# A change to a kernel

A Trainium2 kernel in raw Bass. Each change is traced through the code before it is run; then its result is given, and at the end why.

## The inputs

From the reference program:

~~~python
kernel_name = 'mk_xattn_ffn_d4_seqx_r8_6072d8'
~~~

The reference program's inputs, by name, type and shape:

~~~text
x: float32 [4, 512, 128]
ctx_1024: float32 [4, 32, 128]
mask_B_ik0: int32 [4]
mask_Bx1xSxS2_bk1: bool [4, 1, 512, 32]
L0_xattn_Wq: float32 [128, 512]
L0_xattn_Wk: float32 [128, 512]
L0_xattn_Wv: float32 [128, 512]
L0_xattn_Wo: float32 [512, 128]
L0_xattn_bo: float32 [128]
L0_ffn_gate_w: float32 [8, 128]
L0_ffn_gate_b: float32 [8]
L0_ffn_expert_bias: float32 [8]
L0_ffn_w1: float32 [8, 128, 512]
L0_ffn_b1: float32 [8, 512]
L0_ffn_w2: float32 [8, 512, 128]
L0_ffn_b2: float32 [8, 128]
L1_xattn_Wq: float32 [128, 128]
L1_xattn_Wk: float32 [128, 128]
L1_xattn_Wv: float32 [128, 128]
L1_xattn_Wo: float32 [128, 128]
L1_ffn_gate: float32 [128, 16]
L1_ffn_W1: float32 [16, 128, 256]
L1_ffn_b1: float32 [16, 256]
L1_ffn_W2: float32 [16, 256, 128]
L1_ffn_b2: float32 [16, 128]
L2_xattn_Wq: float32 [128, 128]
L2_xattn_bq: float32 [128]
L2_xattn_Wk: float32 [128, 128]
L2_xattn_bk: float32 [128]
L2_xattn_Wv: float32 [128, 128]
L2_xattn_bv: float32 [128]
L2_xattn_Wo: float32 [128, 128]
L2_xattn_bo: float32 [128]
L2_ffn_fast_b: float32 [16, 16]
L2_ffn_w_fc: float32 [512, 128]
L2_ffn_w_proj: float32 [128, 512]
L2_ffn_u: float32 [512, 16]
L2_ffn_v: float32 [16, 128]
L2_ffn_gate: float32 []
L3_xattn_Wq: float32 [128, 128]
L3_xattn_Wk: float32 [128, 128]
L3_xattn_Wv: float32 [128, 128]
L3_xattn_Wo: float32 [128, 128]
L3_ffn_signatures_raw: float32 [64, 128]
L3_ffn_knot_values: float32 [8]
L3_ffn_temperature: float32 [1]
L3_ffn_compress_w1: float32 [128, 32]
L3_ffn_compress_b1: float32 [32]
L3_ffn_compress_w2: float32 [32, 2]
L3_ffn_compress_b2: float32 [2]
L3_ffn_spline_w1: float32 [64, 2, 16]
L3_ffn_spline_b1: float32 [64, 16]
L3_ffn_spline_w2: float32 [64, 16, 1]
L3_ffn_spline_b2: float32 [64, 1]
L3_ffn_directions: float32 [64, 128]
L3_ffn_norm_gamma: float32 [128]
L3_ffn_norm_beta: float32 [128]
L3_ffn_output_scale: float32 [1]
~~~

## The kernel

This version passes the check below. Parts that the changes do not touch are left out, as marked.

~~~python
from contextlib import ExitStack
import concourse.bass as bass
from concourse import mybir
F32 = mybir.dt.float32
F32R = mybir.dt.float32r
U8 = mybir.dt.uint8
I32 = mybir.dt.int32
ALU = mybir.AluOpType
ACT = mybir.ActivationFunctionType
AX_X = mybir.AxisListType.X
P = 128
B, S, D = 4, 512, 128
W = S // P
# ... lines 14 to 23 left out
KNOTS = 8
CL, TPC = 8, 8
NT = CL * TPC
T = B * W
# ... lines 28 to 33 left out
GRID = 16
TAB = 4 * GRID + 1 + D
COMP = 32
def build(nc, A, out):
    ctx = ExitStack()
    with ctx:
        def sb(name, cols, parts=P, dt=F32):
            return ctx.enter_context(nc.sbuf_tensor(name, [parts, cols], dt))
        def sem(name):
            return ctx.enter_context(nc.semaphore(name))
# ... lines 44 to 46 left out
        bank = [ctx.enter_context(nc.psum_tensor(f"bank{i}", [P, 512], F32)) for i in range(8)]
# ... lines 48 to 54 left out
        mhalf = sb("mhalf", 2 * W)
# ... lines 56 to 85 left out
        aB = {2: VW0, 4: VW0, 6: sb("aB6", B * 512)}
# ... lines 87 to 98 left out
        xnT_all = sb("xnT_all", B * S)
# ... lines 100 to 120 left out
        count = sb("count", 16)
# ... lines 122 to 134 left out
        wall = sb("wall", 2 * 4096)
# ... lines 136 to 152 left out
        raw = sb("raw", NT)
        sgq = sb("sgq", 2 * NT)
        rhs7 = sb("rhs7", CL + NT)
        csum = sb("csum", 2 * CL)
        cw1 = sb("cw1", COMP)
        cb1 = sb("cb1", 1, parts=COMP)
        cw2 = sb("cw2", 2, parts=COMP)
        cb2 = sb("cb2", 2)
        table = sb("table", TAB, parts=NT)
        knots = sb("knots", KNOTS)
        dknots = sb("dknots", KNOTS)
        temp = sb("temp", 2)
        oscale = sb("oscale", 1)
        gamma, beta = sb("gamma", P), sb("beta", P)
        sc7 = aB[4][:, 0:T * NT]
        c7 = sb("c7", 8 * T * 8)
        part7 = xnT_all[:, 0:2 * (KNOTS - 1) * T * 8]
        idx7 = sb("idx7", T * 8, dt=I32)
        st7, mv7, ve7, rs7, nm7 = sb("st7", T * 6), sb("mv7", T * 2), sb("ve7", T), sb("rs7", T), sb("nm7", T)
        sel7 = wall[:, 0:T * NT]
        one7 = wall[:, T * NT:2 * T * NT]
        oneT7 = eT[0:NT, 0:2 * S]
        h7 = e_sb[0:COMP, 0:2 * S]
        comp7 = sb("comp7", T * 2)
        par7 = kB[:, 0:T * (TAB - D)]
        g7, g7b = (kB[:, T * (TAB - D) + i * T * GRID:T * (TAB - D) + (i + 1) * T * GRID] for i in range(2))
        mag7 = sb("mag7", T)
        y7 = h_sb[:, 0:B * S]
        xb7 = h_sb[:, B * S:2 * B * S]
# ... lines 182 to 188 left out
        s_c7 = sem("s_c7")
# ... lines 190 to 194 left out
        s_var = sem("s_var")
        s_rstd = sem("s_rstd")
# ... lines 197 to 206 left out
        s_pw = sem("s_pw")
        s_bo = sem("s_bo")
        s_lg = sem("s_lg")
        s_cs = sem("s_cs")
# ... lines 211 to 218 left out
        s_on = sem("s_on")
# ... lines 220 to 222 left out
        s_res = sem("s_res")
# ... lines 224 to 252 left out
        s_gad = sem("s_gad")
        s_h5, s_r5, s_q5 = sem("s_h5"), sem("s_r5"), sem("s_q5")
        s_sc, s_hc7, s_hg7, s_cp7, s_cb7, s_th7 = (sem(n) for n in (
            "s_sc", "s_hc7", "s_hg7", "s_cp7", "s_cb7", "s_th7"))
        s_sg, s_ex, s_oh, s_ohP, s_ohT, s_tb, s_par, s_yd, s_o7 = (sem(n) for n in (
            "s_sg", "s_ex", "s_oh", "s_ohP", "s_ohT", "s_tb", "s_par", "s_yd", "s_o7"))
# ... lines 259 to 273 stand in the diff
        att_before = {2: 0, 4: 4, 6: 8}
        moe_before = {1: 0, 3: 4}
        tile_before = {1: 0, 3: SLOT_TILES[1]}
        gather_before = {1: 0, 3: 16 * T * TOPK[1]}
        landed = {1: 16 * W * TOPK[1], 3: 16 * W * (TOPK[1] + TOPK[3])}
        def norm_no(l, b):
            return 4 * l + b
# ... lines 281 to 283 left out
        rowbuf = nc.dram_tensor("rowbuf", (NR * P, D), F32, kind="Internal").ap()
        loads = {}
        block = ctx.enter_context(nc.Block())
        @block.sync
        def _(sp):
            def load(s, dst, src):
                sp.dma_start(dst, src).then_inc(s, 16)
                loads[s.name] = loads.get(s.name, 0) + 16
# ... lines 292 to 346 left out
            sp.wait_ge(s_set, 8)
# ... lines 348 to 357 left out
            def tile_load(at, u):
                sp.dma_start(tile_of(xs, u), rowbuf[bass.ds(at * P, P)]).then_inc(s_xs[u // GT], 16)
            def tile_store(at, u):
                sp.dma_start(rowbuf[bass.ds(at * P, P)], tile_of(ys, u)).then_inc(s_ys[u // GT], 16)
            for l in MOE:
                E, C = MOE[l]
                tb = tile_before[l]
                if l == 1:
                    load(s_wall, wall[:, 0:E * C * P].rearrange("p (e f) -> p e f", e=E), A[f"w1_{l}"].rearrange("e p f -> p e f"))
                    load(s_wall, wall[:, WHALF:WHALF + E * C * P].rearrange("p (e f) -> p e f", e=E), A[f"w2_{l}"].rearrange("e p f -> p e f"))
                    sp.wait_ge(s_pp, 8)
                else:
                    load(s_wall, wall[:, 0:E * C * P].rearrange("p (e f) -> p e f", e=E), A[f"w1_{l}"].rearrange("e p f -> p e f"))
                    load(s_wall, wall[:, WHALF:WHALF + E * C * P].rearrange("p (e f) -> p e f", e=E), A[f"w2_{l}"].rearrange("e p f -> p e f"))
# ... lines 372 to 375 left out
                sp.wait_ge(s_es, 1 if l == 1 else 2)
                now = tiles_of(0)
                sp.wait_ge(s_sc_x, gather_before[l] + 16 * T * TOPK[l])
                for u in range(BODY):
                    tile_load(now[u], u)
                for i in range(1, SLOT_TILES[l] // BODY):
                    after = tiles_of(i)
                    for u in range(BODY):
                        sp.wait_ge(s_xt, tb + (i - 1) * BODY + u + 1)
                        tile_load(after[u], u)
                        sp.wait_ge(s_yb, tb + (i - 1) * BODY + u + 1)
                        tile_store(now[u], u)
                    now = after
# ... lines 389 to 396 stand in the diff
        @block.gpsimd
        def _(pool):
            nc.gpsimd.memset(mhalf[:, :], -0.5).then_inc(s_set, 1)
            nc.gpsimd.memset(onerow[:, :], 1.0).then_inc(s_set, 1)
            nc.gpsimd.memset(ones[:, :], 1.0).then_inc(s_res, 1)
            nc.gpsimd.memset(vZ[:, :], 0.0).then_inc(s_set, 1)
# ... lines 403 to 408 left out
            pool.wait_ge(s_res, 1)
            def power(n):
                pool.wait_ge(s_var, n + 1)
# ... lines 412 to 414 left out
                nc.gpsimd.tensor_tensor(rstd[:, :], veps[:, :], mhalf[:, 0:W], ALU.pow).then_inc(s_pw, 1)
                pool.wait_ge(s_pw, n + 1)
                nc.gpsimd.tensor_tensor(nmr[:, :], nmr[:, :], rstd[:, :], ALU.mult).then_inc(s_rstd, 1)
            def scatter(l, b, part):
                pool.wait_ge(s_slot, (b + 1) if l == 1 else B + b + 1)
                if b == 0 and part == 0:
                    pool.wait_ge(s_zero[l], loads[s_zero[l].name])
# ... lines 422 to 434 left out
            def add_bo(b):
                pool.wait_ge(s_xn, norm_no(4, b) + 1)
                nc.gpsimd.tensor_tensor(tile_of(x, b, S).rearrange("p (w f) -> p w f", w=W),
                                        tile_of(x, b, S).rearrange("p (w f) -> p w f", w=W),
                                        bo4[:, :].unsqueeze(1).to_broadcast([P, W, D]), ALU.add).then_inc(s_bo, 1)
# ... lines 440 to 482 left out
            def subtract(t):
# ... lines 484 to 487 left out
                nc.gpsimd.tensor_tensor(tile_of(e_sb, t % 2, 512).rearrange("p (h j) -> p h j", h=H),
                                        tile_of(s_sb, t % 2, 512).rearrange("p (h j) -> p h j", h=H),
                                        mx[:, (t % 2) * H:(t % 2 + 1) * H].unsqueeze(2).to_broadcast([P, H, SK]), ALU.subtract).then_inc(s_sub, 1)
            for n in range(24, 27):
                power(n)
            for t in range(T):
                subtract(t)
# ... lines 495 to 497 left out
                    power(28 + (t - 9) // W)
            power(30)
            power(31)
            pool.wait_ge(s_c7, loads["s_c7"])
            for b in range(B):
                pool.wait_ge(s_res, 21)
# ... lines 504 to 516 stand in the diff
            def bn(n, src):
                for w in range(W):
                    v.bn_stats(stats[:, w * 6:w * 6 + 6], src(w))
                dve.drain()
                if n:
                    dve.wait_ge(s_rstd, n)
# ... lines 523 to 525 left out
                v.tensor_scalar_add(veps[:, :], mv[:, 1:2 * W:2], EPS).then_inc(s_var, 1)
            def stats_of(n, b):
                dve.drain()
                bn(n, lambda w: tile_of(x, b * W + w))
            def normed(n, b, dst=None):
                dve.wait_ge(s_rstd, n + 1)
                if n:
                    dve.wait_ge(s_xT, n)
                for w in range(W):
                    i = v.tensor_scalar(tile_of(xn if dst is None else dst, w), tile_of(x, b * W + w), mv[:, 2 * w:2 * w + 1],
                                        rstd[:, w:w + 1], ALU.subtract, ALU.mult)
                i.then_inc(s_xn, 1)
# ... lines 538 to 540 left out
            def add_y(layer, b):
                k = res_before[layer]
                dve.wait_ge(s_y, b + (k + 1))
                if layer == 4:
                    dve.wait_ge(s_bo, b + 1)
                y = o_ps[b % 2] if layer == 5 else y_ps
                v.tensor_tensor(tile_of(x, b, S), tile_of(x, b, S), y[:, :], ALU.add).then_inc(s_res, 1)
# ... lines 548 to 571 left out
            dve.wait_ge(s_c0, loads["s_c0"])
            v.tensor_tensor(hcT[:, :].rearrange("p (b j) -> p b j", b=B), ctxT[:, :].rearrange("p (b j) -> p b j", b=B),
                            peT[:, :].unsqueeze(1).to_broadcast([P, B, SK]), ALU.add)
            v.tensor_copy(ctxR[:, :].rearrange("p (b r j) -> p b r j", b=B, r=HC),
                          ctxT[:, :].rearrange("p (b j) -> p b j", b=B).unsqueeze(2).to_broadcast([P, B, HC, SK])).then_inc(s_hc, 1)
# ... lines 577 to 583 left out
            def prepare(l, stage):
                i_l = AL.index(l)
                if stage == 0:
                    if l == 2:
                        dve.wait_ge(s_ca, loads["s_ca"])
# ... lines 589 to 599 left out
                elif stage <= B:
                    b = stage - 1
                    v.tensor_tensor(kB[:, b * 512:(b + 1) * 512].rearrange("p (h j) -> p h j", h=H),
                                    kT[:, b * SK:(b + 1) * SK].unsqueeze(1).to_broadcast([P, H, SK]),
                                    mask16[:, :].unsqueeze(2).to_broadcast([P, H, SK]), ALU.mult).then_inc(s_kB, 1)
                else:
# ... lines 606 to 610 left out
                    v.tensor_copy(vb[:, :, HC * DH:VC], mask4[:, :].unsqueeze(1).to_broadcast([P, B * 4, HC])).then_inc(s_vB, 1)
# ... lines 612 to 621 left out
            def ternary(wt, s0, parts):
# ... lines 623 to 628 left out
                v.tensor_tensor(ab[:, :], ab[:, :], t5[:, :], ALU.subtract).then_inc(s_pv, 1)
            def prepare5(stage):
                if stage == 0:
                    dve.wait_ge(s_c5, loads["s_c5"])
# ... lines 633 to 646 left out
                else:
                    dve.wait_ge(s_pp, 12)
                    v.scalar_tensor_tensor(wfcT[:, :], bank[1][:, :], gate5[:, 0:1], wfcT[:, :], ALU.mult, ALU.add).then_inc(s_pv, 1)
            def prepare7(stage):
# ... lines 651 to 653 left out
                dve.wait_ge(s_c7, loads["s_c7"])
# ... lines 655 to 682 left out
            wide = [P, 32, KW]
# ... lines 684 to 698 left out
            def first_largest(one, vals, n, tiles=T):
                w_ = [P, tiles, n]
                most, largest = gred[:, 0:tiles], gred[:, tiles:2 * tiles]
                v.tensor_reduce(most, vals, AX_X, ALU.max)
                dve.drain()
                v.tensor_tensor(one, vals, most.unsqueeze(2).to_broadcast(w_), ALU.is_equal)
                dve.drain()
                v.tensor_tensor(one, one, desc[:, 16 - n:16].unsqueeze(1).to_broadcast(w_), ALU.mult)
                dve.drain()
                v.tensor_reduce(largest, one, AX_X, ALU.max)
                dve.drain()
                v.tensor_tensor(one, one, largest.unsqueeze(2).to_broadcast(w_), ALU.is_equal)
                dve.drain()
# ... lines 712 to 840 left out
            def max_sub(l, t):
# ... lines 842 to 848 left out
                if l == 6:
# ... lines 850 to 854 left out
                    v.tensor_reduce(m, kept, AX_X, ALU.max).then_inc(s_mx, 1)
# ... lines 856 to 860 left out
                v.tensor_tensor(tile_of(e_sb, t % 2, 512).rearrange("p (h j) -> p h j", h=H), s,
                                m.unsqueeze(2).to_broadcast([P, H, SK]), ALU.subtract).then_inc(s_sub, 1)
            def normalise(l, p):
                g = att_before[l] * W + 2 * p
                o = o_ps[p % 2][:, 0:8 * VC].rearrange("p (c v) -> p c v", c=8)
                r = rs[:, :].rearrange("p (c h) -> p c h", c=8)
                dve.wait_ge(s_o, g + 2)
                v.reciprocal(r, o[:, :, HC * DH:VC])
                dve.drain()
                if p % 2 == 0 and p:
                    dve.wait_ge(s_oP, att_before[l] + p // 2)
                v.tensor_tensor(tile_of(on, p % 2, 2 * P).rearrange("p (c h d) -> p c h d", c=8, h=HC),
                                o[:, :, 0:HC * DH].rearrange("p c (h d) -> p c h d", h=HC),
                                r.unsqueeze(3).to_broadcast([P, 8, HC, DH]), ALU.mult).then_inc(s_on, 1)
            def period(l, t):
                if 0 <= t + 1 < T:
                    max_sub(l, t + 1)
                if t >= 3 and t % 2 and t < T + 3:
                    normalise(l, (t - 3) // 2)
                if l == 2 and t in (3, 7):
                    b = (t + 5) // W
                    add_experts(1, b)
                    stats_of(norm_no(2, b), b)
                if l == 4 and t in LATE:
                    b = LATE.index(t) + 1
                    add_experts(3, b)
                    stats_of(norm_no(4, b), b)
                if l == 6 and t == 1:
                    stats_of(norm_no(6, 3), 3)
                if t >= 8 and t % W == 0 and t < 8 + T:
                    b = t // W - 2
                    add_y(l, b)
                    stats_of(norm_no(l + 1, b), b)
# ... lines 894 to 908 left out
            def moe(l):
                E, C = MOE[l]
                tb, n = tile_before[l], MOE[l][1] * P
                def add_bias(s, u, e):
                    dve.wait_ge(s_my, s + (tb + 1))
                    v.tensor_tensor(tile_of(ys, u), bank[6 + u % 2][:, 0:P], b2all[:, bass.ds(e * P, P)], ALU.add).then_inc(s_yb, 1)
                def weight(s, e):
                    if s >= RING:
                        dve.wait_ge(s_hh, s + (tb + 1 - RING))
                    v.tensor_copy(w1s[l][s % RING], wall[:, bass.ds(e * n, n)]).then_inc(s_wc, 1)
# ... lines 919 to 990 left out
            for t in range(-1, 18):
                period(4, t)
            squares(0)
            squares(1)
            period(4, 20)
            for b in range(2):
                add_y(5, b)
                stats_of(24 + b, b)
                squares(b + 2)
            add_y(5, 2)
            stats_of(26, 2)
            add_y(5, 3)
            def c7_(i):
                return c7[:, i * T * 8:(i + 1) * T * 8]
            def per_tile(i):
                return c7_(i).rearrange("p (w n) -> p w n", w=T)
# ... lines 1007 to 1041 stand in the diff
                v.tensor_scalar(buf, buf, 1.0, None, ALU.add)
                dve.drain()
                v.reciprocal(buf, buf)
# ... lines 1045 to 1086 stand in the diff
                v.tensor_tensor(g, g, par[:, ws, 2 * GRID:3 * GRID], ALU.add)
                dve.drain()
                v.scalar_tensor_tensor(g, g, 0.0, par[:, ws, 3 * GRID:4 * GRID], ALU.max, ALU.mult)
                dve.drain()
                m = mag7[:, ws]
                v.tensor_reduce(m, g, AX_X, ALU.add)
                dve.drain()
                v.tensor_tensor(m, m, par[:, ws, 4 * GRID], ALU.add)
# ... lines 1095 to 1119 stand in the diff
            for b in range(B):
                act.dma_start(tile_of(x, b, S).rearrange("p (w f) -> p w f", w=W),
                              A["x"][b].rearrange("(w p) f -> p w f", p=P)).then_inc(s_x[b], 16)
            def copy_xT(n, dst):
                act.wait_ge(s_xT, n + 1)
                a.copy(dst, xT_ps[:, :]).then_inc(s_xnT, 1)
            def all_of(b):
                return tile_of(xnT_all, b, S)
            def w_exp(b):
                act.wait_ge(s_sub0, b + 1)
                p = tile_of(p0, b % 2, 256)
                a.activation(p, p, ACT.Exp, scale=DH0 ** -0.5).then_inc(s_exp0, 1)
            def w_copy(b):
                act.wait_ge(s_pP0, b + 1)
                a.copy(tile_of(pT0, b % 2, 512), e_ps[b % 2][0:64, :]).then_inc(s_pT0, 1)
# ... lines 1135 to 1150 left out
            def normed(l, b):
                n = norm_no(l, b)
                act.wait_ge(s_rstd, n + 1)
                act.wait_ge(s_xT, n)
                dst = {3: tile_of(xn_all, b, S), 7: tile_of(xn7, b, S)}.get(l, xn)
                for w in range(W):
                    i = a.activation(tile_of(dst, w), tile_of(x, b * W + w), ACT.Identity, bias=nmr[:, w:w + 1], scale=rstd[:, w:w + 1])
                i.then_inc(s_xn, 1)
            def turned(l, b):
                n = norm_no(l, b)
                act.wait_ge(s_xT, n + 1)
                if l == 4:
                    a.activation(all_of(b), xT_ps[:, :], ACT.Identity, bias=ones[:, 0:1]).then_inc(s_xnT, 1)
                else:
                    a.copy(all_of(b), xT_ps[:, :]).then_inc(s_xnT, 1)
            def exp(l, t):
                act.wait_ge(s_sub, att_before[l] * W + t + 1)
                e = tile_of(e_sb, t % 2, 512)
                a.activation(e, e, ACT.Exp, scale=1.0 if l == 2 else DH ** -0.5).then_inc(s_exp, 1)
            def copy(l, t):
                act.wait_ge(s_e, att_before[l] * W + t + 1)
                a.copy(tile_of(eT, t % 2, 512), e_ps[t % 2][:, :]).then_inc(s_eT, 1)
            def copy_o(l, b):
                act.wait_ge(s_oP, att_before[l] + b + 1)
                a.copy(oT[:, :], y_ps[:, :]).then_inc(s_oT, 1)
            def copy_logits(b):
                act.wait_ge(s_g, B + b + 1)
                a.copy(lg3[:, b * 64:(b + 1) * 64], xT_ps[:, 0:64]).then_inc(s_lg, 1)
            def period(l, t):
                if l == 2 and t in (1, 5, 9):
                    turned(2, (t + 3) // W)
                if l == 4 and t - 1 in LATE:
                    turned(4, LATE.index(t - 1) + 1)
                if l == 6 and t == 4:
                    turned(6, 3)
                if t >= 11 and t % W == 3 and t < 11 + T:
                    turned(l + 1, (t - 11) // W)
                if l == 2 and t >= 13 and t % W == 1:
                    copy_logits((t - 13) // W)
                if 0 <= t < T:
                    copy(l, t)
                if 0 <= t + 1 < T:
                    exp(l, t + 1)
                if t >= 6 and t % W == 2 and t < 6 + T:
                    copy_o(l, (t - 6) // W)
                if l == 2 and t in (0, 4, 8):
                    normed(2, (t + 4) // W)
                if l == 4 and t in LATE:
                    normed(4, LATE.index(t) + 1)
                if l == 6 and t == 2:
                    normed(6, 3)
                if t >= 9 and t % W == 1 and t < 9 + T:
                    normed(l + 1, (t - 9) // W)
            def prepare(l, stage):
                i_l = AL.index(l)
                if stage == 0:
                    if l == 2:
                        act.wait_ge(s_ca, loads["s_ca"])
# ... lines 1209 to 1211 left out
                    else:
                        a.copy(kT[:, :], bank[0][:, 0:P]).then_inc(s_kT, 1)
                else:
                    b = stage - 1
                    act.wait_ge(s_a, 4 * i_l + b + 1)
                    a.copy(aB[l][:, b * 512:(b + 1) * 512], bank[b % 2][:, :]).then_inc(s_aB, 1)
            def moe(l):
                E, C = MOE[l]
                tb = tile_before[l]
                def rows(s, u, early):
# ... lines 1222 to 1224 left out
                    a.copy(tile_of(xsT, u % 2), bank[4 + u % 2][:, 0:P]).then_inc(s_xc, 1)
# ... lines 1226 to 1252 left out
            def gate_exp():
                act.wait_ge(s_gsub, 1)
                a.activation(gk[:, :], gk[:, :], ACT.Exp).then_inc(s_gexp, 1)
            act.wait_ge(s_cm, loads["s_cm"])
# ... lines 1257 to 1271 left out
            for t in range(-1, 18):
                period(4, t)
            relu5(0)
            for t in (18, 19):
                period(4, t)
            relu5(1)
            period(4, 21)
            relu5(2)
            period(4, 23)
            normed(6, 0)
            turned(6, 0)
            relu5(3)
            normed(6, 1)
            turned(6, 1)
            normed(6, 2)
# ... lines 1287 to 1324 stand in the diff
        @block.tensor
        def _(pe):
            mm = nc.tensor.matmul
            def transposes(n, src=None):
                pe.wait_ge(s_xn, n + 1)
                if not (isinstance(n, int) and n == 0):
# ... lines 1331 to 1334 left out
            def bias_then(layer):
                if layer in bo_row:
                    mm(y_ps[:, :], onerow[0:1, :], bo_row[layer][0:1, :], start=True, stop=False, skip_group_check=True)
            def y_matmul(layer, w, lhsT, rhs, first=True, last=True):
                biased = layer in bo_row
                return mm(tile_of(y_ps, w), lhsT, rhs, start=(first and not biased), stop=last, skip_group_check=biased)
# ... lines 1341 to 1350 left out
            def w_out(b):
                pe.wait_ge(s_res, b + 1)
# ... lines 1353 to 1399 left out
            def out0(g):
                if g == 0:
                    pe.wait_ge(s_pv, 2)
                    pe.wait_ge(s_c1, loads["s_c1"])
# ... lines 1404 to 1408 left out
            pe.wait_ge(s_c0, loads["s_c0"])
# ... lines 1410 to 1435 left out
            pe.wait_ge(s_cm, loads["s_cm"])
# ... lines 1437 to 1447 left out
            ranks(1, 3)
            slot_list(1)
            def turn_x(l, b):
                n = norm_no(l, b)
                src = {3: tile_of(xn_all, b, S), 7: tile_of(xn7, b, S)}.get(l, xn)
                pe.wait_ge(s_xn, n + 1)
# ... lines 1454 to 1459 stand in the diff
            def scores(l, t):
                g = att_before[l] * W + t
                if t % W == 0:
                    pe.wait_ge(s_xnT, norm_no(l, t // W) + 1)
                if t >= 2 and l == 6:
                    pe.wait_ge(s_cs, t - 1)
                elif t >= 2:
                    pe.wait_ge(s_sub, g - 1)
                mm(s_ps[t % 2][:, :], tile_of(xnT_all, t), aB[l][:, (t // W) * 512:(t // W + 1) * 512], start=True, stop=True).then_inc(s_s, 1)
            def e_turn(l, t):
                pe.wait_ge(s_exp, att_before[l] * W + t + 1)
                for c in range(4):
                    i = nc.tensor.transpose(tile_of(e_ps[t % 2], c), e_sb[:, (t % 2) * 512 + c * P:(t % 2) * 512 + (c + 1) * P], ident[:, :])
                i.then_inc(s_e, 1)
            def outputs(l, t):
                p, at = t // 2, (t % 2) * 4 * VC
                pe.wait_ge(s_eT, att_before[l] * W + t + 1)
                if p >= 2:
                    pe.wait_ge(s_on, att_before[l] * 2 + p - 1)
                elif l == 6:
                    pe.wait_ge(s_res, res_before[6] + p)
                for c in range(4):
                    i = mm(o_ps[p % 2][:, at + c * VC:at + (c + 1) * VC],
                           eT[:, (t % 2) * 512 + c * P:(t % 2) * 512 + (c + 1) * P],
                           vB[l][:, ((t // W) * 4 + c) * VC:((t // W) * 4 + c + 1) * VC], start=True, stop=True)
                i.then_inc(s_o, 1)
            def o_turn(l, b):
                pe.wait_ge(s_on, att_before[l] * 2 + 2 * b + 2)
                pe.wait_ge(s_res, b + (res_before[l] + 1))
                for w in range(W):
                    i = nc.tensor.transpose(tile_of(y_ps, w), tile_of(on, w), ident[:, :])
                i.then_inc(s_oP, 1)
            def project(l, b):
                pe.wait_ge(s_oT, att_before[l] + b + 1)
                for w in range(W):
                    i = mm(tile_of(y_ps, w), tile_of(oT, w), wo[l][:, :], start=True, stop=True)
                i.then_inc(s_y, 1)
            def period(l, t):
                if 0 <= t + 2 < T:
                    scores(l, t + 2)
                if t >= 6 and t % W == 2 and t < 6 + T:
                    o_turn(l, (t - 6) // W)
                if 0 <= t < T:
                    e_turn(l, t)
                if t >= 7 and t % W == 3 and t < 7 + T:
                    project(l, (t - 7) // W)
                if 0 <= t - 1 < T:
                    outputs(l, t - 1)
                if l == 2 and t in (0, 4, 8):
                    turn_x(2, (t + 4) // W)
                if l == 4 and t in LATE:
                    turn_x(4, LATE.index(t) + 1)
                if l == 6 and t == 3:
                    turn_x(6, 3)
                if t >= 10 and t % W == 2 and t < 10 + T:
                    turn_x(l + 1, (t - 10) // W)
                if l == 2 and t >= 12 and t % W == 0:
                    logits(3, (t - 12) // W)
            def prepare(l, stage):
                i_l = AL.index(l)
                if stage == 0:
                    if l == 2:
                        pe.wait_ge(s_ca, loads["s_ca"])
                    if l != 2:
                        pe.wait_ge(s_aB, 4 * i_l)
                    mm(bank[0][:, 0:P], wk[l][:, :], ctxT[:, :], start=True, stop=True).then_inc(s_k, 1)
# ... lines 1526 to 1530 left out
                else:
# ... lines 1532 to 1537 left out
                    mm(bank[b % 2][:, :], wq[l][:, :], kB[:, b * 512:(b + 1) * 512], start=True, stop=True).then_inc(s_a, 1)
            def prepare5(stage):
                if stage < 2:
                    if stage == 0:
                        pe.wait_ge(s_c5, loads["s_c5"])
# ... lines 1543 to 1547 left out
                    if stage == 1:
                        mm(bank[0][0:16, 0:P], fbT[:, :], v5[:, :], start=True, stop=True).then_inc(s_pp, 1)
                else:
                    pe.wait_ge(s_pv, 12)
                    mm(bank[1][:, :], t1[:, :], u5T[:, :], start=True, stop=True).then_inc(s_pp, 1)
# ... lines 1553 to 1626 left out
            def hidden5(b):
                pe.wait_ge(s_xnT, norm_no(5, b) + 1)
                for c in range(4):
                    if b:
                        pe.wait_ge(s_r5, b * 4 + (c - 3))
                    mm(bank[2 + c][:, :], tile_of(wfcT, c), tile_of(xnT_all, b, S), start=True, stop=True).then_inc(s_h5, 1)
            def second5(b):
                pe.wait_ge(s_q5, b * 4 + 4)
                if b < 2:
                    pe.wait_ge(s_on, 4 * B - 1 + b)
                else:
                    pe.wait_ge(s_res, b + res_before[5])
# ... lines 1639 to 1644 left out
            for t in range(-2, 17):
                period(4, t)
            hidden5(0)
            period(4, 18)
            hidden5(1)
            period(4, 19)
            second5(0)
            hidden5(2)
            period(4, 22)
            second5(1)
            turn_x(6, 0)
            hidden5(3)
            second5(2)
            turn_x(6, 1)
            second5(3)
            for t in range(-2, 0):
                period(6, t)
            turn_x(6, 2)
            def scores7(b):
# ... lines 1664 to 1710 stand in the diff
    pos = np.arange(SK, dtype=f)[:, None]
    denom = np.power(f(10000.0), f(2.0) * np.arange(D // 2, dtype=f) / f(D))
    ang = pos / denom
    pe = np.zeros((SK, D), f)
    pe[:, 0::2] = np.sin(ang)
    pe[:, 1::2] = np.cos(ang)
# ... lines 1717 to 1736 left out
    I = {k: np.asarray(v) for k, v in inputs.items()}
# ... lines 1738 to 1781 left out
~~~

## The check

Each version is built for the chip and then run in the instruction-level simulator with its race detector on. The run must end, and the outputs must be finite and agree with the reference within bounds. A version can fail by a data race, a semaphore race, a deadlock, NaN or inf, wrong values, a read of memory that it has not written, or a refusal by the build. The simulator fills memory that was never written with NaN and refuses most reads of bytes that still belong to an earlier tile.

## Change 1, to the kernel above

~~~diff
--- before.py
+++ after.py
@@ -259,15 +259,19 @@
         s_xb = sem("s_xb")
         s_ev = sem("s_ev")
         s_n7 = sem("s_n7")
+        s_gm7 = sem("s_gm7")
+        s_p7 = sem("s_p7")
         s_out = sem("s_out")
         def tile_of(buf, i, n=P):
             return buf[:, i * n:(i + 1) * n]
+        def score_bank(b):
+            return bank[(0, 0, 4, 5)[b]]
+        def hidden_bank(b):
+            return bank[(2, 3, 1, 6)[b]]
         def one_bank(b):
-            return bank[(0, 1, 6, 7)[b]]
+            return bank[(1, 6, 0, 1)[b]]
         def table_bank(w):
-            return bank[(2, 3, 4, 5, 0, 1, 6, 7)[w // 2]]
-        def hidden_bank(b):
-            return bank[(1, 6, 7, 0)[b]]
+            return bank[(2, 3, 4, 5, 6, 7, 0, 1)[w // 2]]
         def rank_bank(l, b):
             return bank[6] if l == 1 else bank[2 + b]
         res_before = {0: 0, 2: 4, 4: 8, 5: 12, 6: 16}
@@ -389,8 +393,11 @@
                 for u in range(BODY):
                     sp.wait_ge(s_yb, tb + SLOT_TILES[l] - BODY + u + 1)
                     tile_store(now[u], u)
-            for b in range(B):
-                sp.wait_ge(s_o7, b + 1)
+            for b in (0, 2, 1, 3):
+                if b < 2:
+                    sp.wait_ge(s_p7, b + 1)
+                else:
+                    sp.wait_ge(s_o7, b - 1)
                 sp.dma_start(out[b].rearrange("(w p) f -> p w f", p=P),
                              tile_of(y7, b, S).rearrange("p (w f) -> p w f", w=W)).then_inc(s_out, 16)
             sp.wait_ge(s_out, 16 * B)
@@ -504,13 +511,22 @@
                 nc.gpsimd.tensor_tensor(tile_of(xb7, b, S).rearrange("p (w f) -> p w f", w=W),
                                         tile_of(x, b, S).rearrange("p (w f) -> p w f", w=W),
                                         beta[:, :].unsqueeze(1).to_broadcast([P, W, D]), ALU.add).then_inc(s_xb, 1)
-            for hf in range(2):
-                h = slice(hf * T // 2, (hf + 1) * T // 2)
-                pool.wait_ge(s_var, 33 + hf)
-                nc.gpsimd.tensor_scalar(nm7[:, h], mv7[:, hf * T:(hf + 1) * T:2], -1.0, None, ALU.mult)
-                nc.gpsimd.tensor_tensor(rs7[:, h], ve7[:, h], mhalf[:, :], ALU.pow).then_inc(s_pw, 1)
-                pool.wait_ge(s_pw, 33 + hf)
-                nc.gpsimd.tensor_tensor(nm7[:, h], nm7[:, h], rs7[:, h], ALU.mult).then_inc(s_rstd, 1)
+            def batch7(buf, b):
+                return tile_of(buf, b, S).rearrange("p (w f) -> p w f", w=W)
+            pool.wait_ge(s_var, 33)
+            nc.gpsimd.tensor_scalar(nm7[:, 0:T // 2], mv7[:, 0:T:2], -1.0, None, ALU.mult)
+            nc.gpsimd.tensor_tensor(rs7[:, 0:T // 2], ve7[:, 0:T // 2], mhalf[:, :], ALU.pow).then_inc(s_pw, 1)
+            pool.wait_ge(s_pw, 33)
+            nc.gpsimd.tensor_tensor(nm7[:, 0:T // 2], nm7[:, 0:T // 2], rs7[:, 0:T // 2], ALU.mult).then_inc(s_rstd, 1)
+            for b in range(2):
+                pool.wait_ge(s_n7, b + 1)
+                nc.gpsimd.tensor_tensor(batch7(y7, b), batch7(y7, b), gamma[:, :].unsqueeze(1).to_broadcast([P, W, D]), ALU.mult).then_inc(s_gm7, 1)
+            pool.wait_ge(s_gm7, 1)
+            nc.gpsimd.tensor_tensor(batch7(y7, 0), batch7(y7, 0), batch7(xb7, 0), ALU.add).then_inc(s_p7, 1)
+            pool.wait_ge(s_var, 34)
+            nc.gpsimd.tensor_tensor(rs7[:, T // 2:T], ve7[:, T // 2:T], mhalf[:, :], ALU.pow).then_inc(s_rstd, 1)
+            pool.wait_ge(s_gm7, 2)
+            nc.gpsimd.tensor_tensor(batch7(y7, 1), batch7(y7, 1), batch7(xb7, 1), ALU.add).then_inc(s_p7, 1)
         @block.vector
         def _(dve):
             v = nc.vector
@@ -1007,35 +1023,44 @@
             n_sc = CL + NT
             def cluster_scores(b):
                 dve.wait_ge(s_sc, b + 1)
-                v.tensor_scalar(per_tile(0)[:, b * W:(b + 1) * W], bank[2 + b][:, 0:W * n_sc].rearrange("p (w n) -> p w n", w=W)[:, :, 0:CL],
+                v.tensor_scalar(per_tile(0)[:, b * W:(b + 1) * W], score_bank(b)[:, 0:W * n_sc].rearrange("p (w n) -> p w n", w=W)[:, :, 0:CL],
                                 temp[:, 1:2], 88.0, ALU.mult, ALU.min).then_inc(s_sg, 1)
-            for t in range(-1, 20):
+            for t in range(-1, 16):
                 period(6, t)
-            cluster_scores(0)
+                if t == 12:
+                    cluster_scores(0)
+            add_y(6, 2)
+            dve.drain()
+            normalise(6, 7)
+            stats_of(norm_no(7, 2), 2)
             cluster_scores(1)
-            period(6, 20)
-            cluster_scores(2)
-            def calibrate(dst, fl):
-                idx, low, dif, t = c7_(4), c7_(5), c7_(6), c7_(7)
-                n = T * 8
-                v.tensor_copy(idx7[:, :], fl)
-                dve.drain()
-                v.scalar_tensor_tensor(low, idx7[:, :], float(KNOTS - 2), fl, ALU.min, ALU.is_gt)
-                dve.drain()
-                v.scalar_tensor_tensor(idx, idx7[:, :], float(KNOTS - 2), low, ALU.min, ALU.subtract)
+            add_y(6, 3)
+            stats_of(norm_no(7, 3), 3)
+            TH = T // 2
+            def part_of(buf, hf, n=8):
+                return buf[:, hf * TH * n:(hf + 1) * TH * n]
+            def by_tile(i, hf):
+                return part_of(c7_(i), hf).rearrange("p (w n) -> p w n", w=TH)
+            def calibrate(dst, fl, hf):
+                idx, low, t = (part_of(c7_(i), hf) for i in (4, 5, 7))
+                whole = part_of(idx7, hf)
+                n = TH * 8
+                v.tensor_copy(whole, fl)
+                dve.drain()
+                v.scalar_tensor_tensor(low, whole, float(KNOTS - 2), fl, ALU.min, ALU.is_gt)
+                dve.drain()
+                v.scalar_tensor_tensor(idx, whole, float(KNOTS - 2), low, ALU.min, ALU.subtract)
                 dve.drain()
                 v.tensor_tensor(t, fl, idx, ALU.subtract)
+                dve.drain()
+                line = part7[:, (KNOTS - 1) * n:2 * (KNOTS - 1) * n]
                 for k in range(KNOTS - 1):
-                    v.tensor_scalar(part7[:, k * n:(k + 1) * n], idx, float(k), knots[:, k:k + 1], ALU.is_equal, ALU.mult)
+                    v.tensor_scalar(tile_of(line, k, n), t, dknots[:, k:k + 1], knots[:, k:k + 1], ALU.mult, ALU.add)
+                dve.drain()
                 for k in range(KNOTS - 1):
-                    v.tensor_scalar(part7[:, (KNOTS - 1 + k) * n:(KNOTS + k) * n], idx, float(k), dknots[:, k:k + 1], ALU.is_equal, ALU.mult)
-                dve.drain()
-                v.tensor_reduce(low, part7[:, 0:(KNOTS - 1) * n].rearrange("p (k n) -> p n k", k=KNOTS - 1), AX_X, ALU.add)
-                v.tensor_reduce(dif, part7[:, (KNOTS - 1) * n:2 * (KNOTS - 1) * n].rearrange("p (k n) -> p n k", k=KNOTS - 1), AX_X, ALU.add)
-                dve.drain()
-                v.tensor_tensor(t, t, dif, ALU.mult)
-                dve.drain()
-                v.tensor_tensor(dst, t, low, ALU.add)
+                    v.scalar_tensor_tensor(tile_of(part7, k, n), idx, float(k), tile_of(line, k, n), ALU.is_equal, ALU.mult)
+                dve.drain()
+                v.tensor_reduce(dst, part7[:, 0:(KNOTS - 1) * n].rearrange("p (k n) -> p n k", k=KNOTS - 1), AX_X, ALU.add)
                 dve.drain()
             def sigmoid(buf, count):
                 dve.wait_ge(s_ex, count)
@@ -1045,42 +1070,35 @@
                 dve.drain()
                 v.tensor_scalar(buf, buf, float(KNOTS - 1), None, ALU.mult)
                 dve.drain()
-            cluster_scores(3)
-            sigmoid(c7_(0), 1)
-            dve.wait_ge(s_hc7, B)
-            calibrate(c7_(1), c7_(0))
-            dve.wait_ge(s_cp7, B)
-            v.tensor_tensor(comp7[:, :].rearrange("p (w i) -> p w i", w=T), bank[2][:, 0:2 * T].rearrange("p (w i) -> p w i", w=T),
-                            cb2[:, :].unsqueeze(1).to_broadcast([P, T, 2]), ALU.add).then_inc(s_cb7, 1)
-            first_largest(per_tile(2), per_tile(1), CL)
-            dve.wait_ge(s_ev, B)
-            v.tensor_tensor(sel7[:, :].rearrange("p (w c t) -> p w c t", w=T, t=TPC),
-                            sc7[:, :].rearrange("p (w c t) -> p w c t", w=T, t=TPC),
-                            per_tile(2).unsqueeze(3).to_broadcast([P, T, CL, TPC]), ALU.mult)
-            dve.drain()
-            v.tensor_reduce(per_tile(0), sel7[:, :].rearrange("p (w c t) -> p w t c", w=T, t=TPC), AX_X, ALU.add)
-            dve.drain()
-            v.tensor_scalar(c7_(0), c7_(0), temp[:, 1:2], 88.0, ALU.mult, ALU.min).then_inc(s_sg, 1)
-            sigmoid(c7_(0), 2)
-            calibrate(c7_(1), c7_(0))
-            first_largest(per_tile(3), per_tile(1), TPC)
-            for b in range(B):
-                ws = slice(b * W, (b + 1) * W)
-                v.tensor_tensor(one7[:, b * W * NT:(b + 1) * W * NT].rearrange("p (w c t) -> p w c t", w=W, t=TPC),
-                                per_tile(2)[:, ws].unsqueeze(3).to_broadcast([P, W, CL, TPC]),
-                                per_tile(3)[:, ws].unsqueeze(2).to_broadcast([P, W, CL, TPC]), ALU.mult).then_inc(s_oh, 1)
-            dve.wait_ge(s_th7, 1)
+            def cluster_of(hf):
+                calibrate(part_of(c7_(1), hf), part_of(c7_(0), hf), hf)
+                first_largest(by_tile(2, hf), by_tile(1, hf), CL, TH)
+            def tile_pick(hf):
+                dve.wait_ge(s_ev, 2 * hf + 2)
+                v.tensor_tensor(part_of(sel7, hf, NT).rearrange("p (w c t) -> p w c t", w=TH, t=TPC),
+                                part_of(sc7, hf, NT).rearrange("p (w c t) -> p w c t", w=TH, t=TPC),
+                                by_tile(2, hf).unsqueeze(3).to_broadcast([P, TH, CL, TPC]), ALU.mult)
+                dve.drain()
+                v.tensor_reduce(by_tile(0, hf), part_of(sel7, hf, NT).rearrange("p (w c t) -> p w t c", w=TH, t=TPC), AX_X, ALU.add)
+                dve.drain()
+                v.tensor_scalar(part_of(c7_(0), hf), part_of(c7_(0), hf), temp[:, 1:2], 88.0, ALU.mult, ALU.min).then_inc(s_sg, 1)
+            def tile_of_cluster(hf):
+                calibrate(part_of(c7_(1), hf), part_of(c7_(0), hf), hf)
+                first_largest(by_tile(3, hf), by_tile(1, hf), TPC, TH)
+                for b in (2 * hf, 2 * hf + 1):
+                    ws = slice((b % 2) * W, (b % 2 + 1) * W)
+                    v.tensor_tensor(one7[:, b * W * NT:(b + 1) * W * NT].rearrange("p (w c t) -> p w c t", w=W, t=TPC),
+                                    by_tile(2, hf)[:, ws].unsqueeze(3).to_broadcast([P, W, CL, TPC]),
+                                    by_tile(3, hf)[:, ws].unsqueeze(2).to_broadcast([P, W, CL, TPC]), ALU.mult).then_inc(s_oh, 1)
             par = par7[:, :].rearrange("p (w n) -> p w n", w=T)
             co = comp7[:, :].rearrange("p (w i) -> p w i", w=T)
-            def half(buf, hf, n):
-                return buf[:, hf * (T // 2) * n:(hf + 1) * (T // 2) * n].rearrange("p (w n) -> p w n", n=n)
-            for hf in range(2):
-                ws = slice(hf * T // 2, (hf + 1) * T // 2)
-                wide = [P, T // 2, GRID]
-                g, g2 = half(g7, hf, GRID), half(g7b, hf, GRID)
+            def splines(hf):
+                ws = slice(hf * TH, (hf + 1) * TH)
+                over = [P, TH, GRID]
+                g, g2 = (part_of(buf, hf, GRID).rearrange("p (w n) -> p w n", n=GRID) for buf in (g7, g7b))
                 dve.wait_ge(s_par, 4 * hf + 4)
-                v.tensor_tensor(g, par[:, ws, 0:GRID], co[:, ws, 0:1].to_broadcast(wide), ALU.mult)
-                v.tensor_tensor(g2, par[:, ws, GRID:2 * GRID], co[:, ws, 1:2].to_broadcast(wide), ALU.mult)
+                v.tensor_tensor(g, par[:, ws, 0:GRID], co[:, ws, 0:1].to_broadcast(over), ALU.mult)
+                v.tensor_tensor(g2, par[:, ws, GRID:2 * GRID], co[:, ws, 1:2].to_broadcast(over), ALU.mult)
                 dve.drain()
                 v.tensor_tensor(g, g, g2, ALU.add)
                 dve.drain()
@@ -1095,25 +1113,44 @@
                 dve.drain()
                 v.tensor_scalar(m, m, oscale[:, 0:1], None, ALU.mult)
                 dve.drain()
-                for w in range(hf * T // 2, (hf + 1) * T // 2):
+                for w in range(hf * TH, (hf + 1) * TH):
                     v.scalar_tensor_tensor(tile_of(y7, w), table_bank(w)[:, (w % 2) * TAB + TAB - D:(w % 2 + 1) * TAB],
                                            mag7[:, w:w + 1], tile_of(xn7, w), ALU.mult, ALU.add)
                 dve.drain()
-                for w in range(hf * T // 2, (hf + 1) * T // 2):
+                for w in range(hf * TH, (hf + 1) * TH):
                     v.bn_stats(st7[:, w * 6:w * 6 + 6], tile_of(y7, w))
                 dve.drain()
-                for w in range(hf * T // 2, (hf + 1) * T // 2):
+                for w in range(hf * TH, (hf + 1) * TH):
                     v.bn_aggr(mv7[:, 2 * w:2 * w + 2], st7[:, w * 6:w * 6 + 6])
                 dve.drain()
                 v.tensor_scalar_add(ve7[:, ws], mv7[:, hf * T + 1:(hf + 1) * T:2], EPS).then_inc(s_var, 1)
-            for b in range(B):
-                y = tile_of(y7, b, S)
-                dve.wait_ge(s_n7, b + 1)
-                y3 = y.rearrange("p (w f) -> p w f", w=W)
-                v.tensor_tensor(y3, y3, gamma[:, :].unsqueeze(1).to_broadcast([P, W, D]), ALU.mult)
-                dve.drain()
-                dve.wait_ge(s_xb, b + 1)
-                v.tensor_tensor(y, y, tile_of(xb7, b, S), ALU.add).then_inc(s_o7, 1)
+            sigmoid(part_of(c7_(0), 0), 1)
+            cluster_of(0)
+            cluster_scores(2)
+            tile_pick(0)
+            cluster_scores(3)
+            sigmoid(part_of(c7_(0), 0), 2)
+            tile_of_cluster(0)
+            dve.wait_ge(s_cp7, B)
+            v.tensor_tensor(comp7[:, :].rearrange("p (w i) -> p w i", w=T), bank[7][:, 0:2 * T].rearrange("p (w i) -> p w i", w=T),
+                            cb2[:, :].unsqueeze(1).to_broadcast([P, T, 2]), ALU.add).then_inc(s_cb7, 1)
+            sigmoid(part_of(c7_(0), 1), 3)
+            cluster_of(1)
+            tile_pick(1)
+            sigmoid(part_of(c7_(0), 1), 4)
+            tile_of_cluster(1)
+            dve.wait_ge(s_th7, 1)
+            splines(0)
+            splines(1)
+            for w in range(TH, T):
+                v.scalar_tensor_tensor(tile_of(y7, w), tile_of(y7, w), mv7[:, 2 * w:2 * w + 1], gamma[:, :], ALU.subtract, ALU.mult)
+            dve.drain()
+            dve.wait_ge(s_rstd, 34)
+            dve.wait_ge(s_xb, B)
+            for w in range(TH, T):
+                i = v.scalar_tensor_tensor(tile_of(y7, w), tile_of(y7, w), rs7[:, w:w + 1], tile_of(xb7, w), ALU.mult, ALU.add)
+                if w % W == W - 1:
+                    i.then_inc(s_o7, 1)
         @block.scalar
         def _(act):
             a = nc.scalar
@@ -1287,38 +1324,52 @@
             period(6, -1)
             turned(6, 2)
             def tile_scores(b):
-                act.wait_ge(s_sg, b + 1)
+                act.wait_ge(s_sc, b + 1)
                 a.copy(sc7[:, b * W * NT:(b + 1) * W * NT].rearrange("p (w n) -> p w n", w=W),
-                       bank[2 + b][:, 0:W * (CL + NT)].rearrange("p (w n) -> p w n", w=W)[:, :, CL:]).then_inc(s_ev, 1)
-            for t in range(20):
-                period(6, t)
-            tile_scores(0)
-            tile_scores(1)
-            period(6, 21)
-            tile_scores(2)
-            period(6, 23)
-            act.wait_ge(s_c7, loads["s_c7"])
-            act.wait_ge(s_sg, B)
-            a.activation(c7[:, 0:T * 8], c7[:, 0:T * 8], ACT.Exp).then_inc(s_ex, 1)
-            tile_scores(3)
-            for b in range(B):
+                       score_bank(b)[:, 0:W * (CL + NT)].rearrange("p (w n) -> p w n", w=W)[:, :, CL:]).then_inc(s_ev, 1)
+            def exp7(hf, count):
+                act.wait_ge(s_sg, count)
+                a.activation(c7[:, hf * T * 4:(hf + 1) * T * 4], c7[:, hf * T * 4:(hf + 1) * T * 4], ACT.Exp).then_inc(s_ex, 1)
+            def gelu7(b):
                 act.wait_ge(s_hc7, b + 1)
                 if b >= 2:
                     act.wait_ge(s_cp7, b - 1)
                 a.activation(tile_of(h7, b % 2, S), hidden_bank(b)[0:COMP, :], ACT.Gelu, bias=cb1[:, 0:1]).then_inc(s_hg7, 1)
-            act.wait_ge(s_cb7, 1)
-            a.activation(comp7[:, :], comp7[:, :], ACT.Tanh).then_inc(s_th7, 1)
-            act.wait_ge(s_sg, B + 1)
-            a.activation(c7[:, 0:T * 8], c7[:, 0:T * 8], ACT.Exp).then_inc(s_ex, 1)
-            for b in range(B):
-                act.wait_ge(s_ohP, b + 1)
-                a.copy(tile_of(oneT7, b % 2, S), one_bank(b)[0:NT, :]).then_inc(s_ohT, 1)
-                for w in range(2 * b, 2 * b + 2):
+            def table_rows(hf):
+                for b in (2 * hf, 2 * hf + 1):
+                    act.wait_ge(s_ohP, b + 1)
+                    a.copy(tile_of(oneT7, b % 2, S), one_bank(b)[0:NT, :]).then_inc(s_ohT, 1)
+                for w in range(4 * hf, 4 * hf + 4):
                     act.wait_ge(s_tb, w + 1)
                     a.copy(par7[:, 2 * w * (TAB - D):(2 * w + 2) * (TAB - D)].rearrange("p (w n) -> p w n", w=2),
                            table_bank(2 * w)[:, 0:2 * TAB].rearrange("p (w n) -> p w n", w=2)[:, :, 0:TAB - D]).then_inc(s_par, 1)
+            for t in range(15):
+                period(6, t)
+                if t == 13:
+                    tile_scores(0)
+            copy(6, 15)
+            turned(7, 1)
+            tile_scores(1)
+            act.wait_ge(s_c7, loads["s_c7"])
+            exp7(0, 2)
+            copy_o(6, 3)
+            normed(7, 2)
+            turned(7, 2)
+            tile_scores(2)
+            normed(7, 3)
+            turned(7, 3)
+            tile_scores(3)
+            exp7(0, 4)
+            exp7(1, 5)
             for b in range(B):
-                act.wait_ge(s_rstd, 33 + b // 2)
+                gelu7(b)
+            act.wait_ge(s_cb7, 1)
+            a.activation(comp7[:, :], comp7[:, :], ACT.Tanh).then_inc(s_th7, 1)
+            table_rows(0)
+            exp7(1, B + 2)
+            table_rows(1)
+            act.wait_ge(s_rstd, 33)
+            for b in range(2):
                 for w in range(b * W, (b + 1) * W):
                     i = a.activation(tile_of(y7, w), tile_of(y7, w), ACT.Identity, bias=nm7[:, w:w + 1], scale=rs7[:, w:w + 1])
                 i.then_inc(s_n7, 1)
@@ -1454,6 +1505,9 @@
                 pe.wait_ge(s_xnT, n)
                 if l == 3 and b:
                     pe.wait_ge(s_lg, b)
+                if l == 7 and b in (1, 2):
+                    pe.wait_ge(s_sg, b)
+                    pe.wait_ge(s_ev, b)
                 for w in range(W):
                     i = nc.tensor.transpose(tile_of(xT_ps, w), tile_of(src, w), ident[:, :])
                 i.then_inc(s_xT, 1)
@@ -1664,47 +1718,63 @@
                 n = CL + NT
                 pe.wait_ge(s_xnT, norm_no(7, b) + 1)
                 for w in range(W):
-                    i = mm(bank[2 + b][:, w * n:(w + 1) * n], tile_of(xnT_all, b * W + w), rhs7[:, :], start=True, stop=True)
+                    i = mm(score_bank(b)[:, w * n:(w + 1) * n], tile_of(xnT_all, b * W + w), rhs7[:, :], start=True, stop=True)
                 i.then_inc(s_sc, 1)
             def compress7(b):
                 mm(hidden_bank(b)[0:COMP, :], cw1[:, :], tile_of(xnT_all, b, S), start=True, stop=True).then_inc(s_hc7, 1)
-            for t in range(18):
-                period(6, t)
-            pe.wait_ge(s_c7, loads["s_c7"])
-            scores7(0)
-            scores7(1)
-            for t in (18, 19):
-                period(6, t)
-            scores7(2)
-            pe.wait_ge(s_on, 6 * B)
-            compress7(0)
-            compress7(1)
-            period(6, 22)
-            scores7(3)
-            pe.wait_ge(s_res, 21)
-            compress7(2)
-            compress7(3)
-            pe.wait_ge(s_ev, 1)
-            for b in range(B):
+            def compressed7(b):
                 pe.wait_ge(s_hg7, b + 1)
                 for w in range(W):
                     t = b * W + w
-                    i = mm(bank[2][:, 2 * t:2 * t + 2], h7[:, (b % 2) * S + w * P:(b % 2) * S + (w + 1) * P], cw2[:, :], start=True, stop=True)
+                    i = mm(bank[7][:, 2 * t:2 * t + 2], h7[:, (b % 2) * S + w * P:(b % 2) * S + (w + 1) * P], cw2[:, :], start=True, stop=True)
                 i.then_inc(s_cp7, 1)
-            pe.wait_ge(s_cb7, 1)
-            for b in range(B):
+            def turn_ones(b):
                 pe.wait_ge(s_oh, b + 1)
                 for w in range(W):
                     t = b * W + w
                     i = nc.tensor.transpose(one_bank(b)[0:NT, w * P:(w + 1) * P], one7[:, t * NT:(t + 1) * NT], ident[:, :])
                 i.then_inc(s_ohP, 1)
-            for b in range(B):
+            def table_of(b):
                 pe.wait_ge(s_ohT, b + 1)
                 for w in range(W):
                     t = b * W + w
                     i = mm(table_bank(t)[:, (t % 2) * TAB:(t % 2 + 1) * TAB], oneT7[:, (b % 2) * S + w * P:(b % 2) * S + (w + 1) * P], table[:, :], start=True, stop=True)
                     if w % 2:
                         i.then_inc(s_tb, 1)
+            for t in range(15):
+                period(6, t)
+                if t == 12:
+                    pe.wait_ge(s_c7, loads["s_c7"])
+                    scores7(0)
+            e_turn(6, 15)
+            outputs(6, 14)
+            project(6, 2)
+            outputs(6, 15)
+            scores7(1)
+            o_turn(6, 3)
+            project(6, 3)
+            pe.wait_ge(s_cs, T)
+            compress7(0)
+            compress7(1)
+            turn_x(7, 2)
+            scores7(2)
+            turn_x(7, 3)
+            scores7(3)
+            compress7(2)
+            compress7(3)
+            pe.wait_ge(s_res, 21)
+            for b in range(B):
+                compressed7(b)
+            for hf in range(2):
+                if hf:
+                    pe.wait_ge(s_cb7, 1)
+                turn_ones(2 * hf)
+                turn_ones(2 * hf + 1)
+                if hf == 0:
+                    pe.wait_ge(s_sg, B)
+                    pe.wait_ge(s_ev, B)
+                table_of(2 * hf)
+                table_of(2 * hf + 1)
 def constants(np):
     f = np.float32
     rows = np.arange(P)
~~~

### Trace

1. The hunks in order.
 - Names: `s_gm7`, `s_p7`; `score_bank` (0,0,4,5), `hidden_bank` (2,3,1,6), `one_bank` (1,6,0,1), `table_bank` reordered.
 - SP: stores in order 0, 2, 1, 3 on `s_p7`/`s_o7`.
 - Pool: the tail is split. Batches 0 and 1 of `y7` get gamma and beta on Pool; half 1 only needs `rs7`.
 - DVE: periods stop at t=15 with a hand-written tail; `calibrate` works per half on `part7`; tile pick, one-hots and `splines` work per half; the final affine is for tiles 8..15.
 - ACT: periods stop at 14, then a hand tail; `exp7`, `gelu7`, `table_rows`.
 - PE: `turn_x(7, 1|2)` gains `s_sg`/`s_ev` waits; periods stop at 14, then a hand tail; the compressor output moves to bank 7.

2. Is any work lost from the dropped periods (T=16, W=4)?
 - DVE needs `add_y(6,2)` (t=16), `normalise(6,7)` (17) and `add_y(6,3)` (20). All are in the tail, with both `stats_of`.
 - ACT needs `copy(6,15)`, `turned(7,1)`, `normed(7,2)`, `copy_o(6,3)`, `turned(7,2)`, `normed(7,3)`, `turned(7,3)`. All are listed.
 - PE needs `e_turn(15)`, `outputs(14)`, `project(2)`, `outputs(15)`, `o_turn(3)`, `turn_x(7,2)`, `project(3)`, `turn_x(7,3)`. All are listed.

 Nothing is lost among the printed lines.

3. SP: `s_p7` reaches 1 and 2 from Pool's two adds, and `s_o7` reaches 1 and 2 from tiles 11 and 15. The waits 1, 1, 2, 2 cover batches 0, 2, 1, 3.

4. Could the early scores deadlock?
 - PE issues `scores7(0)` after period 12, waiting `s_xnT` 29, which is ACT `turned(7,0)` at t=11.
 - DVE `cluster_scores(0)` comes after its period 12, and ACT `tile_scores(0)` after its period 13.
 - PE `turn_x(7,1)` at t=14 then waits `s_sg` 1 and `s_ev` 1. ACT period 13 needs `exp(14)`, fed by DVE's `max_sub(14)` at t=13 and Pool; neither needs PE's t=14.
 - In the tail, `scores7(1)` needs `turned(7,1)`, and `cluster_scores(1)` gives `s_sg` 2, which releases `exp7(0, 2)`, then `copy_o(6,3)`, `project(6,3)` and `add_y(6,3)`.

 No cycle here.

5. Do the later counts agree? On DVE `s_sg` goes: clusters 0, 1 → 2; cluster 2 → 3; `tile_pick(0)` → 4; cluster 3 → 5; `tile_pick(1)` → 6. ACT waits 2, 4, 5, 6 and raises `s_ex` to 1, 2, 3, 4, the four `sigmoid` counts. `gelu7` precedes `s_cb7`; `turn_ones(0)` needs `s_oh` 1 from `tile_of_cluster(0)`, which needs `s_ex` 2, before the gelus on ACT. `exp7(1, B + 2)` follows `table_rows(0)`, which PE feeds without `s_cb7`. No hang.

6. PSUM banks. The bank aliases for `s_ps`, `e_ps`, `o_ps`, `xT_ps`, `y_ps` are on lines left out, so only the waits can be followed.
 - Bank 0: scores 0 are drained by `s_sg`/`s_ev` before `turn_x(7,1)`; scores 1 likewise before `turn_x(7,2)`.
 - Bank 1: `compress7(2)` is read by gelu 2, seen by PE through `s_hg7` 3 before `turn_ones(0)`. Later `turn_ones(3)` follows `table_of(0)`'s wait on `s_ohT` 1.
 - Bank 5: PE waits `s_sg` 4 before `table_of(0)`, yet cluster 3 is count 5. Is bank 5 overwritten early? `turn_ones(0)` already waited `s_oh` 1, and DVE raises that after cluster 3 and several drains. That closes it.
 - Bank 7: `table_of(2)` waits `s_cb7`. Banks 0 and 1 in `table_of(3)` follow `s_ohT` 4.

7. SBUF aliases. `h7` lies in `e_sb`: gelu 0 waits `s_hc7` 1, behind `e_turn(15)` on PE, whose queue completes matmuls in program order. `oneT7` lies in `eT`, last read by `outputs(15)`, also ahead. `line` and the products lie in `part7`, which is `xnT_all[:, 0:2 * (KNOTS - 1) * T * 8]`. With n = 8·8 = 64, the products take columns 0..447 and `line` 448..895. Those are transposed batch 0 (0..511) and most of batch 1 (512..1023).

8. Who still reads those columns when `calibrate` for half 0 writes them? Readers: `scores7(0)`, `scores7(1)`, and `compress7(0)`, `compress7(1)`, which take `tile_of(xnT_all, b, S)` as moving operand. The removed block held `dve.wait_ge(s_hc7, B)` directly before the first `calibrate`. The new text has no DVE wait on `s_hc7` anywhere. Does another wait imply it? PE order is:
 `project(6, 3)`, `pe.wait_ge(s_cs, T)`, `compress7(0)`, `compress7(1)`.
 DVE waits before the first write:
 - `cluster_scores(1)`: `s_sc` 2, raised before the compress matmuls.
 - `add_y(6, 3)`: `s_y` 3 + 17 = 20, raised by the last matmul of `project(6,3)`, also before them.
 - `stats_of(norm_no(7, 3), 3)`: `s_rstd` 31, from Pool's `power(30)`, fed by `stats_of` of batch 2; its printed waits reach no compress matmul. Three lines of `power` and three of `bn` are left out.
 - `sigmoid(part_of(c7_(0), 0), 1)`: `s_ex` 1, from `exp7(0, 2)`, which ACT issues before `copy_o(6,3)`, hence before `project(6,3)`.
 - `calibrate` itself has only `dve.drain()`, which says nothing about PE.

9. Could the left-out lines order it? A wait there serves every norm, 0 through 31, so `s_hc7` is unlikely in them; for norm 30 it would also stall, since `compress7` follows `project(6,3)`. `s_cp7` is waited by DVE only after `tile_of_cluster(0)`, too late. So the write of `line` and the reads of `compress7(0)` and `compress7(1)` share SBUF bytes with no semaphore between them. The Trainium skill's architecture page states that engines run in parallel and meet only through semaphores, and that unsynchronised access to the same memory is a hazard. In time, several DVE instructions lie between `s_y` and the write, so values may well come out right, but a race detector asks for the order.

10. Remaining places. Half 1's `calibrate` comes after `s_cp7` B, hence after every compress. The arithmetic of `calibrate` is the same sum: one k matches, giving t·dknot + knot. DVE's final loops read `mv7` after a drain, and `rs7` after `s_rstd` 34, raised by Pool's second `pow`. `mhalf` has 2·W = 8 columns, matching T // 2. Pool's adds read `xb7`, written earlier by Pool; its later wait on `s_pw` 33, raised by a Pool instruction issued after those writes, covers them.

11. Forecast: banks, counts and the hand-unrolled tails hold up. The lost `s_hc7` wait leaves DVE's first `part7` write unordered against PE's reads of `xnT_all` batches 0 and 1. The expected first failure is a data race there; a pass would need the detector to judge only by the simulated times.

Verdict before the run: it fails with a data race (chance of passing: 17 in 100).

### Result

The version failed with a data race.

~~~text
PsumBankConflict: PSUM bank conflict (core 0): DVE READ(bank0) and the earlier Activation READ(bank0) both use PSUM bank 0, partitions 0-31, and nothing orders them: the earlier instruction is Activation instruction #587 and engine DVE is only synchronized with Activation instructions through #586.
Prior Instruction I-8084 : ACT TensorCopy wait:S[s_sc]>=2 out=[dt.float32@VW0_set+256:[[2048, 128], [1, 256]]] in=[dt.float32@bank0_set+8:[[512, 128], [72, 4], [1, 64]]]  update:S[s_ev]++1
Current Instruction I-5048 : DVE TensorScalarPtr wait:S[s_sc]>=2 out=[dt.float32@c7_set+32:[[1024, 128], [1, 32]]] in=[dt.float32@bank0_set:[[512, 128], [72, 4], [1, 8]], dt.float32@temp_set+1:[[2, 128], [1, 1]], 88] op0=AluOpType.mult reverse0=False op1=AluOpType.min reverse1=False apply_transpose=False is_tensor_scalar_addr=False is_scalar_tensor_tensor=False is_tensor_tensor_scan=False negate_second_output=False  update:S[s_sg]++1
~~~

## Trying a fix

The message pairs two reads of bank 0, partitions 0-31. The prior one is ACT's `a.copy` in `tile_scores(1)`; the current one is DVE's `v.tensor_scalar` in `cluster_scores(1)`. Both wait only for `s_sc` 2. Change 1 replaced ACT's `s_sg` wait, which had put it behind DVE, with `s_sc`; and DVE knows ACT only through #586. Reads collide too, so ACT must again follow DVE in every batch. DVE raises `s_sg` for clusters 0, 1, 2, then `tile_pick(0)`, then cluster 3: the counts are 1, 2, 3 and 5. Making DVE wait on `s_ev` would delay the exponentials behind the copies. Step 8's dropped `s_hc7` wait is another lost order: calibration of half 0 needs count 2, since only batches 0 and 1 share its columns.

~~~diff
--- before.py
+++ after.py
@@ -1126,4 +1126,5 @@
                 v.tensor_scalar_add(ve7[:, ws], mv7[:, hf * T + 1:(hf + 1) * T:2], EPS).then_inc(s_var, 1)
             sigmoid(part_of(c7_(0), 0), 1)
+            dve.wait_ge(s_hc7, 2)
             cluster_of(0)
             cluster_scores(2)
@@ -1325,5 +1326,5 @@
             turned(6, 2)
             def tile_scores(b):
-                act.wait_ge(s_sc, b + 1)
+                act.wait_ge(s_sg, (1, 2, 3, 5)[b])
                 a.copy(sc7[:, b * W * NT:(b + 1) * W * NT].rearrange("p (w n) -> p w n", w=W),
                        score_bank(b)[:, 0:W * (CL + NT)].rearrange("p (w n) -> p w n", w=W)[:, :, CL:]).then_inc(s_ev, 1)
~~~

Each score bank is now read by DVE first and ACT second, and `part7` is written only after both early compress matmuls. The new waits should not cycle: `cluster_scores(2)` needs `turned(7, 2)`, which precedes `tile_scores(2)`; `cluster_scores(3)` needs only `s_ev` 2 and `turned(7, 3)`; the compress matmuls follow `project(6, 3)`, which does not need the calibration. The main risk is a later fault in the split tail or a bank alias on a left-out line. Chance of passing: 79 in 100.

The patched version passed the check.

The pass confirms that the two readers are now ordered and that the waits do not cycle; it was not run on a chip. The patch cures the fault. It also puts `exp7(0, 4)`, which needs only count 4, behind count 5, because `tile_scores(3)` stands before it on ACT. The `s_hc7` wait was not tested alone, so the pass does not show whether it is needed. The try's "`cluster_scores(3)` needs only `s_ev` 2 and `turned(7, 3)`" is incomplete: on DVE it also stands behind `s_ex` 1 and `s_hc7` 2, which `turned(7, 3)` already implies. The try's "Making DVE wait on `s_ev` would delay the exponentials behind the copies" is false: in ACT's program order `exp7(0, 2)` already follows `tile_scores(1)`, and every later `exp7` follows `tile_scores(3)`.

## Why change 1 failed

The Trainium skill's PSUM page gives the deciding rule: ScalarE and VectorE reads of one bank and quadrant at once collide, raise `PSUM_COLLISION` and can return wrong data. Before the change, `act.wait_ge(s_sg, b + 1)` kept ACT's copy behind DVE's read. PE's waits in `turn_x` order the next writer, not the two readers. On a chip the run is at risk if the two reads overlap in time.

The trace in hindsight. The forecast of a data race was right, but by a wrong cause: step 8 blamed `part7` against `compress7`, while the message reports two readers of one bank. Step 1's list for ACT leaves out that `tile_scores` now waits on `s_sc` instead of `s_sg`. Step 6 tested later writers of bank 0 and never set ACT's read against DVE's. Step 11 is false in saying that the banks hold up and in placing the first failure at `part7`. The race of step 8 is likely real by the printed waits, partly resting on left-out lines of `power` and `bn`.

To carry over. When a wait on one reader's semaphore is removed or replaced by the producer's, check whether two engines now read the same PSUM bank and quadrant unordered; two reads that overlap in time also collide.
